# Reusing the last three output-weight chunks from the bound-scan buffer instead of loading them again, with schedule constants retuned

A Trainium2 kernel in Tile, reviewed for correctness before it was run.

## The reference

~~~python
import numpy as np
import jax
import jax.numpy as jnp
def _softmax(x, axis=-1):
    return jax.nn.softmax(x, axis=axis)
def _gelu(x):
    return jax.nn.gelu(x, approximate=True)
def _silu(x):
    return jax.nn.silu(x)
def _sigmoid(x):
    return jax.nn.sigmoid(x)
def _layernorm(x, axis=-1, eps=1e-05):
    m = jnp.mean(x, axis=axis, keepdims=True)
    v = jnp.var(x, axis=axis, keepdims=True)
    return (x - m) / jnp.sqrt(v + eps)
def _scatter_add(tgt, idx, src, axis=0):
    return tgt.at[idx].add(src)
def _segment_sum(src, seg, n):
    return jax.ops.segment_sum(src, seg, n)
kernel_name = 'mk_gnn_preln_d1_gnn_r8_733625'
def setup_inputs(seed: int=0):
    np.random.seed(seed)
    _w = jnp.asarray
    def _rec_inputs():
        import jax
        import jax.numpy as jnp
        _gk = jax.random.key(seed)
        x = -0.0005963 + 1.001 * jax.random.normal(jax.random.fold_in(_gk, 1), (384, 1024), jnp.float32)
        _s = jax.random.randint(jax.random.fold_in(_gk, 2), (3072,), 0, 384, jnp.int32)
        _d = jax.random.randint(jax.random.fold_in(_gk, 3), (3072,), 0, 384, jnp.int32)
        _loop = jnp.arange(384, dtype=jnp.int32)
        src = jnp.concatenate([_s, _d, _loop])
        dst = jnp.concatenate([_d, _s, _loop])
        _o = jnp.argsort(dst, stable=True)
        src = src[_o]
        dst = dst[_o]
        edge_type_5 = jax.random.randint(jax.random.fold_in(_gk, 12), (6528,), 0, 5, jnp.int32)
        return (x, src, dst, edge_type_5)
    x, src, dst, edge_type_5 = _rec_inputs()
    def _L0_gnn_setup():
        import jax, jax.numpy as jnp
        import numpy as np
        N = 384
        E = 12288
        IN_F = 1024
        OUT_F = 1024
        H = 16
        D = OUT_F // H
        NUM_ETYPES = 4
        def _build_mask(edge_index, edge_type, edge_type_weights, dtype):
            src, dst = (edge_index[0], edge_index[1])
            w = jax.nn.softplus(edge_type_weights)
            mask = jnp.full((N, N), -jnp.inf, dtype=dtype)
            mask = mask.at[src, dst].set(w[edge_type - 1])
            diag = jnp.diagonal(mask)
            idx = jnp.arange(N)
            mask = mask.at[idx, idx].set(jnp.where(jnp.isneginf(diag), w[3], diag))
            return mask
        key = jax.random.key(seed)
        ks = jax.random.split(key, 20)
        p = lambda k, shape: jax.random.normal(k, shape, dtype=jnp.float32) * 0.02
        return {'x': jax.random.normal(ks[0], (N, IN_F), dtype=jnp.float32), 'edge_index': jax.random.randint(ks[1], (2, E), 0, N), 'edge_type': jax.random.randint(ks[2], (E,), 1, NUM_ETYPES + 1), 'edge_type_weights': jnp.ones((NUM_ETYPES,), jnp.float32) + 0.1 * jax.random.normal(ks[3], (NUM_ETYPES,), dtype=jnp.float32), 'wq': p(ks[4], (OUT_F, IN_F)), 'bq': p(ks[5], (OUT_F,)), 'wk': p(ks[6], (OUT_F, IN_F)), 'bk': p(ks[7], (OUT_F,)), 'wv': p(ks[8], (OUT_F, IN_F)), 'bv': p(ks[9], (OUT_F,)), 'wiq': p(ks[10], (OUT_F, OUT_F)), 'biq': p(ks[11], (OUT_F,)), 'wik': p(ks[12], (OUT_F, OUT_F)), 'bik': p(ks[13], (OUT_F,)), 'wiv': p(ks[14], (OUT_F, OUT_F)), 'biv': p(ks[15], (OUT_F,)), 'wo': p(ks[16], (OUT_F, OUT_F)), 'bo': p(ks[17], (OUT_F,))}
    _L0_gnn_all = _L0_gnn_setup()
    _L0_gnn_in = {k: v for k, v in _L0_gnn_all.items() if k in ('edge_type_weights', 'wq', 'bq', 'wk', 'bk', 'wv', 'bv', 'wiq', 'biq', 'wik', 'bik', 'wiv', 'biv', 'wo', 'bo')}
    del _L0_gnn_all
    return {'x': x, 'src': src, 'dst': dst, 'edge_type_5': edge_type_5, 'L0_gnn_edge_type_weights': _L0_gnn_in['edge_type_weights'], 'L0_gnn_wq': _L0_gnn_in['wq'], 'L0_gnn_bq': _L0_gnn_in['bq'], 'L0_gnn_wk': _L0_gnn_in['wk'], 'L0_gnn_bk': _L0_gnn_in['bk'], 'L0_gnn_wv': _L0_gnn_in['wv'], 'L0_gnn_bv': _L0_gnn_in['bv'], 'L0_gnn_wiq': _L0_gnn_in['wiq'], 'L0_gnn_biq': _L0_gnn_in['biq'], 'L0_gnn_wik': _L0_gnn_in['wik'], 'L0_gnn_bik': _L0_gnn_in['bik'], 'L0_gnn_wiv': _L0_gnn_in['wiv'], 'L0_gnn_biv': _L0_gnn_in['biv'], 'L0_gnn_wo': _L0_gnn_in['wo'], 'L0_gnn_bo': _L0_gnn_in['bo']}
def reference(x, src, dst, edge_type_5, L0_gnn_edge_type_weights, L0_gnn_wq, L0_gnn_bq, L0_gnn_wk, L0_gnn_bk, L0_gnn_wv, L0_gnn_bv, L0_gnn_wiq, L0_gnn_biq, L0_gnn_wik, L0_gnn_bik, L0_gnn_wiv, L0_gnn_biv, L0_gnn_wo, L0_gnn_bo):
    import jax
    import jax.numpy as jnp
    def _L0_gnn_ref(x, edge_index, edge_type, edge_type_weights, wq, bq, wk, bk, wv, bv, wiq, biq, wik, bik, wiv, biv, wo, bo):
        import jax, jax.numpy as jnp
        import numpy as np
        N = 384
        E = 12288
        IN_F = 1024
        OUT_F = 1024
        H = 16
        D = OUT_F // H
        NUM_ETYPES = 4
        def _build_mask(edge_index, edge_type, edge_type_weights, dtype):
            src, dst = (edge_index[0], edge_index[1])
            w = jax.nn.softplus(edge_type_weights)
            mask = jnp.full((N, N), -jnp.inf, dtype=dtype)
            mask = mask.at[src, dst].set(w[edge_type - 1])
            diag = jnp.diagonal(mask)
            idx = jnp.arange(N)
            mask = mask.at[idx, idx].set(jnp.where(jnp.isneginf(diag), w[3], diag))
            return mask
        q = x @ wq.T + bq
        k = x @ wk.T + bk
        v = x @ wv.T + bv
        q2 = (q @ wiq.T + biq).reshape(N, H, D).transpose(1, 0, 2)
        k2 = (k @ wik.T + bik).reshape(N, H, D).transpose(1, 0, 2)
        v2 = (v @ wiv.T + biv).reshape(N, H, D).transpose(1, 0, 2)
        mask = _build_mask(edge_index, edge_type, edge_type_weights, x.dtype)
        scale = 1.0 / np.sqrt(D).astype(np.float32)
        scores = jnp.einsum('hnd,hmd->hnm', q2, k2) * scale + mask[None]
        attn = jax.nn.softmax(scores, axis=-1)
        out = jnp.einsum('hnm,hmd->hnd', attn, v2)
        out = out.transpose(1, 0, 2).reshape(N, OUT_F)
        return out @ wo.T + bo
    edge_index = jnp.stack([src, dst])
    h = jnp.maximum(_layernorm(x, axis=-1), 0.0)
    x = x + _L0_gnn_ref(h, edge_index, edge_type_5, L0_gnn_edge_type_weights, L0_gnn_wq, L0_gnn_bq, L0_gnn_wk, L0_gnn_bk, L0_gnn_wv, L0_gnn_bv, L0_gnn_wiq, L0_gnn_biq, L0_gnn_wik, L0_gnn_bik, L0_gnn_wiv, L0_gnn_biv, L0_gnn_wo, L0_gnn_bo)
    return x
_drawn_inputs = setup_inputs
def setup_inputs(seed=0):
    import zlib
    import numpy as np
    out = dict(_drawn_inputs(seed))
    spreads = {}
    factors = {'L0_gnn_edge_type_weights': 61.398,
     'L0_gnn_wq': 8.0,
     'L0_gnn_bq': 8.0,
     'L0_gnn_wk': 8.0,
     'L0_gnn_bk': 64.0,
     'L0_gnn_bv': 7.187,
     'L0_gnn_wiq': 8.0,
     'L0_gnn_biq': 35.58,
     'L0_gnn_wik': 8.0,
     'L0_gnn_bik': 64.0,
     'L0_gnn_biv': 4.526,
     'L0_gnn_bo': 2.887}
    for name, (base, spread) in spreads.items():
        noise = np.random.default_rng([zlib.crc32(name.encode()), seed]).standard_normal(out[name].shape)
        drawn = base * np.exp(spread * noise) if base else spread * noise
        out[name] = jnp.asarray(drawn.astype(out[name].dtype))
    for name, factor in factors.items():
        out[name] = (out[name] * factor).astype(out[name].dtype)
    return out
~~~

## The kernel before

This version passed the check below.

Parts that the change does not touch are left out, as marked.

~~~python
from contextlib import ExitStack
import concourse.bass as bass
import concourse.tile as tile
from concourse import mybir
from concourse.masks import make_identity
from concourse._compat import with_exitstack
F32 = mybir.dt.float32
F32R = mybir.dt.float32r
I32 = mybir.dt.int32
F16 = mybir.dt.float16
PSC = 1024.0
BF16 = mybir.dt.bfloat16
AF = mybir.ActivationFunctionType
OP = mybir.AluOpType
AX = mybir.AxisListType
N, D, NT, KT, NP = 384, 1024, 3, 8, 8
E = 6528
EC = E // 128
CELLS = N * N
EPS = 1e-5
P = dict(
    pre=11.98,
    rate=2.666,
    avlag=7,
    slack=0.6,
    act0=6.868,
    dve0=5.838,
    pool0=8.736,
    pb=6,
    lead=3,
    first=[7],
    gate=3.239,
    mll=3.154,
    ds=[0.0, -0.08, 0.0, 0.0, 0.0, 0.0, 0.0, 0.47, 0.47, 0.47, -0.35, 0.27, -0.35, 0.76, -0.35, -0.35, -0.35, -1.59,
        -0.2, -0.35, -0.59, -0.35, -0.36, 0.31],
    da=[1.19, 0.16, 1.23, 1.48, -0.3, -0.37, -0.37, -0.37],
    pool=[0, 1, 0, 1, 0, 1, 0, 1, 0, 1, 0, 1, 0, 1, 0, 1, 0, 1, 0, 1, 0, 1, 0, 1, 0, 0, 0, 1, 0, 1, 0, 1, 0, 0, 0,
        1, 0, 0, 0, 1, 0, 1, 0, 0, 0, 0, 0, 1],
    last=[5, 0, 2, 1, 3, 4, 6],
    sp=dict(row=5.6, bv=41.0, biv=55.55, turn=75.6, kb=88.0, v2t=111.14, gq=118.19, gk=126.86, ob=147.73),
    due=dict(v2l=1.03, ss=0.11, gkd=-2.65, lo=1.37),
    wait=0.08,
    late=0.336,
    dl=0.568,
    selat=3.916,
    selby=1.857,
)
@with_exitstack
def gnn_kernel(ctx: ExitStack, tc: tile.TileContext, x, edges, erows, etw, wq, wk, wv, wiq, wik, wiv, wo,
               bcol, bo, out):
    nc = tc.nc
    const = ctx.enter_context(tc.tile_pool(name="const", bufs=1))
    big = ctx.enter_context(tc.tile_pool(name="big", bufs=1))
    wpool = ctx.enter_context(tc.tile_pool(name="wpool", bufs=4))
    work = ctx.enter_context(tc.tile_pool(name="work", bufs=2))
    psum = ctx.enter_context(tc.tile_pool(name="psum", bufs=2, space=bass.MemoryType.PSUM))
    dram = ctx.enter_context(tc.tile_pool(name="dram", bufs=1, space=bass.MemoryType.DRAM))
    ctx.enter_context(tc.manual_schedule())
    ACT, DVE, POOL, SP = nc.scalar, nc.vector, nc.gpsimd, nc.sync
    EB = 6
    NTAB, RNG = 3, EC // 3
    JI = [0, 1, 3, 5, 8, 11, 14, RNG]
    WARM = (24, 6, 0)
    ON_POOL = {(j, o) for j in range(24) for o in range(2) if P["pool"][2 * j + o]}
    def bank(tag):
        return psum.tile([128, 512], F32, tag=tag, name=tag, bufs={"g": 3, "s": 4}.get(tag, 1))
    def gtile(tag):
        return big.tile([128, 2, KT, N], F32R, tag=tag, name=tag)
    chunks = [("v", m) for m in range(8)] + [("q", m) for m in range(8)]
    chunks += [("iv", k) for k in range(8)] + [("k", m) for m in range(8)]
    for p in range(8):
        chunks += [("iq", p), ("ik", p)]
    chunks += [("o", k) for k in range(8)]
    W = {"v": wv, "q": wq, "k": wk, "iq": wiq, "ik": wik, "iv": wiv, "o": wo}
    raw, whl = {}, {}
    NCH = len(chunks)
    def load(w):
        if w >= NCH:
            return
        n, m = chunks[w]
        raw[w] = wpool.tile([128, D], F32, tag="raw", name="raw", bufs=4)
        nc.sync.dma_start(raw[w], W[n][m])
    def weight_scale(w):
        n = chunks[w][0]
        if n in ("iq", "ik"):
            return u_w[n[1]]
        return {"iv": u_iv, "o": u_o}.get(n)
    def planes_of(w):
        if chunks[w][0] in ("v", "q", "k"):
            whl[w] = [wpool.tile([128, D], F32R, tag="whl", name="whl", bufs=8) for _ in range(2)]
        else:
            t = wpool.tile([128, 2, D], F16, tag="whl", name="whl", bufs=8)
            whl[w] = [t[:, 0, :], t[:, 1, :]]
    def split_hi(w, dve=False):
        if w >= NCH:
            return
        planes_of(w)
        sc = weight_scale(w)
        hi = whl[w][0]
        if sc is not None:
            if dve:
                nc.vector.tensor_scalar(hi, raw[w], sc, None, op0=OP.mult)
            else:
                nc.scalar.activation(hi, raw[w], AF.Copy, scale=sc)
        elif dve:
            nc.vector.tensor_copy(hi, raw[w])
        else:
            nc.scalar.activation(hi, raw[w], AF.Copy)
    def split_lo(w, eng=None):
        if w < NCH:
            hi, lo = whl[w]
            sc = weight_scale(w)
            if sc is not None:
                nc.vector.scalar_tensor_tensor(lo, raw[w], sc, hi, op0=OP.mult, op1=OP.subtract)
            else:
                (eng or nc.vector).tensor_tensor(lo, raw[w], hi.bitcast(F32), OP.subtract)
    scans = [("iv", m, 1) for m in range(8)] + [("k", m, 5) for m in range(8)] + [("iq", m, 2) for m in range(8)]
    scans += [("ik", m, 3) for m in range(8)] + [("o", m, 4) for m in range(8)]
    scan = big.tile([128, 3, D], F32, tag="g5", name="scan")
    def scan_load(i):
        SP.dma_start(scan[:, i % 3, :], W[scans[i][0]][scans[i][1]])
    def scan_sum(i):
        x, (n, m, j) = scan[:, i % 3, :], scans[i]
        ACT.activation(x, x, AF.Abs if n in ("iv", "o") else AF.Square, accum_out=l1[:, j, m:m + 1])
    def power(t, u, src):
        nc.vector.tensor_reduce(t, src, axis=AX.X, op=OP.max)
        nc.vector.tensor_scalar(t.bitcast(I32), t.bitcast(I32), 0x7F800000, None, op0=OP.bitwise_and)
        nc.vector.tensor_scalar(t, t, 1.0e-30, 2.0 ** -14, op0=OP.max, op1=OP.mult)
        nc.vector.reciprocal(u, t)
    def split(w, lo_eng=None):
        split_hi(w)
        split_lo(w, lo_eng)
    G3 = gtile("g3")
    xall = G3.bitcast(F32).rearrange("p a k n -> p (a k n)")
    xt = [xall[:, t * D:(t + 1) * D] for t in range(NT)]
    xn = [xall[:, (NT + t) * D:(NT + t + 1) * D] for t in range(NT)]
    ert = work.tile([128, N], F32, tag="e", name="er", bufs=EB)
    er = ert[:, :2 * EC].bitcast(I32)
    for t in range(NT):
        nc.sync.dma_start(xt[t], x[t * 128:(t + 1) * 128, :])
    nc.sync.dma_start(er, erows)
    load(0)
    ed = const.tile([128, 3 * EC], I32, name="ed")
    nc.sync.dma_start(ed, edges)
    load(1)
    bc = const.tile([128, 48], F32, name="bc")
    nc.sync.dma_start(bc, bcol)
    ew = const.tile([128, 4], F32, name="ew")
    nc.sync.dma_start(ew, etw.partition_broadcast(128))
    ident = const.tile([128, 128], F32, name="ident")
    make_identity(nc, ident)
    upper = const.tile([128, 128], F32, name="upper")
    small = const.tile([128, 48], F32, name="small")
    epsc, sq, dump = (small[:, c:c + 1] for c in range(3))
    w8, vmax = small[:, 4:16], small[:, 16:24]
    t_v, u_v, t_iv, u_iv, t_v2, u_v2, t_o, u_o, t_sum, u_sum, t_out = (small[:, c:c + 1] for c in range(24, 35))
    ones = small[:, 36:37].bitcast(BF16)[:, 0:1]
    bias_ao = small[:, 40:48]
    l1 = const.tile([128, 6, 9], F32, name="l1")
    l1h = l1.bitcast(BF16).rearrange("p a (c two) -> p a c two", two=2)[:, :, :, 1]
    nc.vector.memset(epsc, EPS / 4)
    nc.scalar.activation(sq, epsc, AF.Sqrt)
    edge = const.tile([128, 4, EC], F32, name="edge")
    key, cnt, val = (edge[:, c, :] for c in range(3))
    idx = edge[:, 3, :].bitcast(I32)
    tmpe = ed.bitcast(F32).rearrange("p (a c) -> p a c", a=3)
    tabs = [dram.tile([CELLS + 128, 1], F32, name=f"tab{g}") for g in range(NTAB)]
    ma = const.tile([128, NT, N], F32, name="ma")
    krow = dram.tile([EC, 128], F32, name="krow")
    mbt = {}
    hb = {}
    def mask_consts():
        nc.gpsimd.memset(upper, 1.0)
        nc.gpsimd.memset(ones, 1.0)
        nc.gpsimd.affine_select(upper, upper, pattern=[[1, 128]], compare_op=OP.is_gt, fill=0.0, base=0,
                                channel_multiplier=-1)
        nc.gpsimd.iota(dump.bitcast(I32), pattern=[[0, 1]], base=CELLS, channel_multiplier=1)
        nc.gpsimd.tensor_copy(w8[:, 8:9], dump.bitcast(I32))
        nc.gpsimd.memset(ma, 0.0)
    def mask_fill():
        nc.gpsimd.memset(ma, -3.0e38)
        for j in range(NT):
            nc.gpsimd.tensor_scalar(ma[:, j, j * 128:(j + 1) * 128], ident, 3.0e38, -3.0e38, op0=OP.mult, op1=OP.add)
    def table_clear(g):
        nc.sync.dma_start(tabs[g][:CELLS, :].rearrange("(p m) o -> p (m o)", p=128),
                          ma.rearrange("p t n -> p (t n)"))
    def mask_floats():
        nc.gpsimd.tensor_copy(ed.bitcast(F32), ed)
    def mask_keys():
        nc.gpsimd.tensor_scalar(tmpe[:, 0, :], tmpe[:, 0, :], float(N), None, op0=OP.mult)
        nc.gpsimd.tensor_tensor(key, tmpe[:, 0, :], tmpe[:, 1, :], OP.add)
    def softplus_a():
        nc.vector.tensor_scalar(w8[:, 0:4], ew, 0.0, None, op0=OP.max)
        nc.vector.scalar_tensor_tensor(w8[:, 4:8], ew, -1.0, ew, op0=OP.mult, op1=OP.min)
# ... lines 195 to 208 left out
    krt = work.tile([128, N], F32, tag="e", name="kr", bufs=EB)
# ... lines 210 to 216 left out
    PA = 6
    sc_order = [r * RNG + j for j in range(RNG) for r in range(NTAB)]
    def parts(g):
        return [(r * RNG + g * PA, min(r * RNG + (g + 1) * PA, (r + 1) * RNG)) for r in range(NTAB)]
    krv = {}
    def key_load(g, s):
        if s == 0:
            t = work.tile([128, 2, NT, N], F32, tag="pt", name="rows")
# ... lines 225 to 230 left out
    def mask_base():
        for j in range(NT):
            d = work.tile([128, 128], F32, tag="d", name="d", bufs=1)
# ... lines 234 to 236 left out
    def mask_detect(c):
        junk = work.tile([128, 128], mybir.dt.bfloat16, tag="junk", name="junk", bufs=2)
        nc.vector.scalar_tensor_tensor(junk, rows[c], key[:, c:c + 1], upper,
                                       op0=OP.is_equal, op1=OP.mult, accum_out=cnt[:, c:c + 1])
    def mask_index(j0, j1):
        k, n, i, t0 = (a.rearrange("p (r j) -> p r j", r=NTAB)[:, :, j0:j1] for a in (key, cnt, idx, tmpe[:, 0, :]))
# ... lines 243 to 249 left out
    def mask_load(g):
        if g % 2 == 0:
            mbt["t"] = work.tile([128, 2, NT, N], F32, tag="pt", name="mbs")
# ... lines 253 to 257 left out
    lnt = work.tile([128, N], F32, tag="e", name="lnt", bufs=EB)
    var, negm, root, vq, inv, rstd = (lnt[:, c:c + NT] for c in (4, 8, 12, 16, 20, 24))
    var = lnt[:, 1:2 * NT:2]
    rrow = work.tile([128, N], F32, tag="rb", name="rrow", bufs=1)
# ... lines 262 to 291 left out
    def ln_transpose(t):
        pss = []
        for half in range(2):
# ... lines 295 to 298 left out
            pss.append(ps)
        return pss
    def ln_hi(t, half, ps, eng=None):
        hi = hT[:, 0, half * 4:half * 4 + 4, t * 128:(t + 1) * 128]
        if eng is None:
            nc.scalar.activation(hi, ps.rearrange("p (k n) -> p k n", k=4), AF.Relu)
        else:
            eng.tensor_scalar(hi, ps.rearrange("p (k n) -> p k n", k=4), 0.0, None, op0=OP.max)
    def ln_lo(t, half, ps):
        hi = hT[:, 0, half * 4:half * 4 + 4, t * 128:(t + 1) * 128]
        lo = hT[:, 1, half * 4:half * 4 + 4, t * 128:(t + 1) * 128]
        nc.vector.scalar_tensor_tensor(lo, ps.rearrange("p (k n) -> p k n", k=4), 0.0, hi.bitcast(F32),
                                       op0=OP.max, op1=OP.subtract)
    def warm(n):
# ... lines 313 to 331 left out
    key_rows()
    load(2)
    load(3)
    for s in range(NTAB):
        key_load(0, s)
# ... lines 337 to 347 left out
    for c in (slice(0, 512), slice(512, D)):
        ACT.activation(whl[0][0][:, c], raw[0][:, c], AF.Copy)
    for c in (slice(0, 512), slice(512, D)):
        POOL.tensor_tensor(whl[0][1][:, c], raw[0][:, c], whl[0][0][:, c].bitcast(F32), OP.subtract)
    load(4)
    ln_hi(2, 0, p2[0], nc.vector)
    ln_hi(2, 1, p2[1])
# ... lines 355 to 367 left out
    mask_keys()
    def mm3(ps, lhi, llo, rhi, rlo, first, last):
        nc.tensor.matmul(ps, lhi, rhi, start=first, stop=False)
        nc.tensor.matmul(ps, lhi, rlo, start=False, stop=False)
        nc.tensor.matmul(ps, llo, rhi, start=False, stop=last)
    def colmm(ps, w, src, k):
        hi, lo = whl[w]
        mm3(ps[:, :N], hi[:, k * 128:(k + 1) * 128], lo[:, k * 128:(k + 1) * 128],
            src[:, 0, k, :], src[:, 1, k, :], k == 0, k == KT - 1)
    cols = const.tile([128, 64], F32, name="cols")
    ncol = [0]
    def col(n=1):
        c = ncol[0]
        ncol[0] += n
        return cols[:, c:c + n]
    GI = {"q": 2, "k": 3}
    top, t_p, u_p, u_w, t_g, u_g = ({n: col() for n in "qk"} for _ in range(6))
# ... lines 385 to 388 left out
    SMALL = 2.0 ** -10
    FS = {}
    def v_f(m):
        f = FS[m] = work.tile([128, N], F32, tag="e", name="f", bufs=EB)
        DVE.tensor_tensor(f, gps.pop(m)[:, :N], rrow, OP.mult)
    def v_e(m):
        ACT.activation(vF[:, m, :], FS[m], AF.Identity, bias=bc[:, 16 + m:17 + m])
        ACT.activation(FS.pop(m), vF[:, m, :], AF.Abs, accum_out=l1[:, 0, m:m + 1])
    def v_hi(k):
        ACT.activation(vT[:, 0, k, :], vF[:, k, :], AF.Copy, scale=u_v)
# ... lines 399 to 424 left out
    def bias_sums():
        for n, b, c in (("q", 24, 1.0), ("k", 32, 1.0), ("", 8, 1.0 / 32.0)):
            ACT.activation(jk8, bc[:, b:b + 8], AF.Square, scale=c, accum_out=l1[:, GI.get(n, 5), 8:9])
    def bound_sums(j, tag="s"):
        ps = bank(tag)
        nc.tensor.matmul(ps[:, 0:8], ones.to_broadcast([128, 128]), l1h[:, j, 0:8], start=True, stop=True)
        return ps[:, 0:8]
    def row_sums(j, tag):
        ps = bank(tag)
        nc.tensor.matmul(ps[:, 0:9], ones.to_broadcast([128, 128]), l1h[:, j, :], start=True, stop=True)
        return ps
    def k_bound():
        DVE.tensor_reduce(top["k"], hb["k"][:, 0:9], axis=AX.X, op=OP.add)
        root_over(top["k"], 32.0)
        plane_scale("k", 2.0 ** -8)
        rrk["t"] = work.tile([128, N], F32, tag="rk", name="rrk", bufs=1)
# ... lines 441 to 459 left out
    def k_f(m):
        f = FS[24 + m] = work.tile([128, N], F32, tag="e", name="f", bufs=EB)
        DVE.tensor_tensor(f, gps.pop(24 + m)[:, :N], rrk["t"], OP.mult)
    def k_hi(m):
        if not kT:
            k_home()
        ACT.activation(kT["t"][:, 0, m, :], FS[24 + m], AF.Identity, bias=bku[:, m:m + 1])
# ... lines 467 to 477 left out
    def q_f(m):
        f = FS[8 + m] = work.tile([128, N], F32, tag="e", name="f", bufs=EB)
        DVE.tensor_tensor(f, gps.pop(8 + m)[:, :N], rrow, OP.mult)
    vhl, accs = {}, []
    def iv_mm(k, i):
        if k == 0:
            accs.append(bank("ssssag"[i]))
        hi, lo = whl[16 + k]
        t, h = divmod(i, 2)
        mm3(accs[i], vT[:, 0, k, t * 128:(t + 1) * 128], vT[:, 1, k, t * 128:(t + 1) * 128],
            hi[:, h * 512:(h + 1) * 512], lo[:, h * 512:(h + 1) * 512], k == 0, k == KT - 1)
    def v2_early():
        tv = work.tile([128, 512], F32, tag="tv", name="tv", bufs=1)
# ... lines 491 to 505 left out
    def v2_parts(i):
        t, h = divmod(i, 2)
        if not vhl:
            vhl["t"] = big.tile([128, NT, 2 * NP, 2, 64], F16, tag="g4", name="vhl")
        return (vhl["t"][:, t, h * 8:h * 8 + 8, s, :] for s in range(2)), accs[i].rearrange("p (a b) -> p a b", a=8)
    def v2_hi(i):
        (hi, lo), a = v2_parts(i)
        ACT.activation(hi, a, AF.Copy, scale=u_v2)
    def v2_lo(i):
        (hi, lo), a = v2_parts(i)
        DVE.scalar_tensor_tensor(lo, a, u_v2, hi, op0=OP.mult, op1=OP.subtract)
    G3q = gtile("g3").rearrange("p a k n -> p (a k n)")
    qF = G3q.bitcast(F32)[:, 0:KT * N].rearrange("p (k n) -> p k n", k=KT)
    qT = G3q.bitcast(F16)[:, 2 * KT * N:].rearrange("p (a k n) -> p a k n", a=2, k=KT)
    h1 = {}
    def o_home():
# ... lines 522 to 524 left out
        h1["xb"] = [res[:, t, :] for t in range(NT)]
    bob = scan[:, 2, :]
    W0, WO, J = 32, NCH - 8, 24
    qk2, gps, oacc, ptv = {}, {}, {}, []
    sps, es, sts, pls, avs = {}, {}, {}, {}, {}
    TERMS = ((0, 0), (1, 0), (0, 1))
    OT = [(0, 0, 512), (0, 512, D), (1, 0, 512), (1, 512, D), (2, 0, 512), (2, 512, 768), (2, 768, D)]
    tasks, alloc, frees = {}, {}, {}
    end = {("lo", 0): 0.0, ("lo", 1): 5.3, ("hi", 2): 3.1, ("hi", 1): 2.1, ("load", 4): 6.8, "keys": 7.2}
    def task(name, eng, dur, fn, deps=(), lag=0.2, takes="", frees_at=None):
        tasks[name] = (eng, dur, fn, [d for d in deps if d in tasks or d in end], lag)
        alloc[name] = takes.split()
        frees[name] = frees_at or []
    def pt_setup():
        for _ in range(2):
            f = work.tile([128, 2 * NT * N], F32, tag="pt", name="pt").bitcast(F16)
            ptv.extend(f[:, j * 6 * N:(j + 1) * 6 * N].rearrange("p (c n) -> p c n", c=6) for j in range(2))
    def chunk_mm(c, k):
        if k == 0:
            gps[c] = bank("g")
        if c == 1:
            steps = [(0, b, q) for q in range(KT) for b in range(2)] + [(1, 0, q) for q in range(KT)]
            for a, b, q in steps[3 * k:3 * k + 3]:
                nc.tensor.matmul(gps[c][:, :N], whl[1][a][:, q * 128:(q + 1) * 128], hT[:, b, q, :],
                                 start=(a == b == q == 0), stop=(a == 1 and q == KT - 1))
            return
        colmm(gps[c], c, {"iq": qT, "ik": kT.get("t")}.get(chunks[c][0], hT), k)
    def qk_hi(c):
        n, p = chunks[c]
        g = n[1]
        t = qk2[g, p] = work.tile([128, 2, N], F16, tag=g + "2", name=g + "2", bufs=3)
# ... lines 556 to 570 left out
    def do_ttr(j, o):
        if o == 0:
            sts[j] = work.tile([128, 6], F32, tag="st", name="st", bufs=6)
            es[j] = {}
        es[j][o] = work.tile([128, N], F32, tag="e", name="e", bufs=EB)
        DVE.tensor_tensor_reduce(es[j][o], sps[j][o][:, :N], ma[:, j % 3, :], nscale, 3.0e38, OP.add, OP.min,
                                 sts[j][:, o:o + 1])
    def do_exp(j, o):
        ACT.activation(es[j][o], es[j][o], AF.Exp, bias=sts[j][:, o:o + 1], scale=-1.0, accum_out=sts[j][:, 2 + o:3 + o])
    def recip(j):
        DVE.reciprocal(sts[j][:, 4:6], sts[j][:, 2:4])
    def rscale(j):
        DVE.tensor_scalar(sts[j][:, 4:6], sts[j][:, 4:6], PSC, None, op0=OP.mult)
    def do_norm(j, o):
        POOL.tensor_tensor(es[j][o], es[j][o], sts[j][:, 4 + o:5 + o].to_broadcast([128, N]), OP.mult)
    def do_hi(j, o):
        pls[j, o] = work.tile([128, 2, N], F16, tag="pp", name="pp", bufs=PB)
        if (j, o) in ON_POOL:
            ACT.activation(pls[j, o][:, 0, :], es[j][o], AF.Copy)
        else:
            ACT.activation(pls[j, o][:, 0, :], es[j][o], AF.Copy, scale=sts[j][:, 4 + o:5 + o])
    def do_lo(j, o):
        if (j, o) in ON_POOL:
            POOL.tensor_tensor(pls[j, o][:, 1, :], es[j][o], pls[j, o][:, 0, :], OP.subtract)
        else:
            DVE.scalar_tensor_tensor(pls[j, o][:, 1, :], es[j][o], sts[j][:, 4 + o:5 + o], pls[j, o][:, 0, :],
                                     op0=OP.mult, op1=OP.subtract)
    def do_turn(j, o):
        p, t = divmod(j, 3)
        SP.dma_start_transpose(ptv[(2 * p + o) % 4][:, :, t * 128:(t + 1) * 128],
                               pls.pop((j, o)).rearrange("p a n -> p (a n)"))
    def do_av(p):
        ps = avs[p] = bank("a")
        for k in range(3):
            for j, (sv, sp) in enumerate(TERMS):
                for o in range(2):
                    h = 2 * p + o
                    nc.tensor.matmul(ps[o * 64:o * 64 + 64, :N], vhl["t"][:, k, h, sv, :], ptv[h % 4][:, 3 * sp + k, :],
                                     start=(k == 0 and j == 0), stop=(k == 2 and j == 2))
    def ao_hi(p):
        ACT.activation(h1["ao"][:, 0, p, :], avs[p][:, :N], AF.Identity, bias=bias_ao[:, p:p + 1])
    def ao_lo(p):
        DVE.scalar_tensor_tensor(h1["ao"][:, 1, p, :], avs.pop(p)[:, :N], bias_ao[:, p:p + 1], h1["ao"][:, 0, p, :],
                                 op0=OP.add, op1=OP.subtract)
    def omm(a, k):
        t, c0, c1 = OT[a]
        if k == 0:
            oacc[a] = bank("ssggssg"[a])
        hh, ll = (z[:, c0:c1] for z in whl[WO + k])
        mm3(oacc[a][:, :c1 - c0], h1["ao"][:, 0, k, t * 128:(t + 1) * 128],
            h1["ao"][:, 1, k, t * 128:(t + 1) * 128], hh, ll, k == 0, k == KT - 1)
    def finish(a):
        t, c0, c1 = OT[a]
        y = h1["xb"][t][:, c0:c1]
        DVE.scalar_tensor_tensor(y, oacc[a][:, :c1 - c0], t_out, y, op0=OP.mult, op1=OP.add)
        (ACT if a == P["last"][-1] else SP).dma_start(out[t * 128:(t + 1) * 128, c0:c1], y)
    def residual(i):
        t, h = divmod(i, 2)
        c = slice(h * 512, h * 512 + 512)
        POOL.tensor_tensor(h1["xb"][t][:, c], h1["xb"][t][:, c], bob[:, c], OP.add)
    def out_bound():
        power(t_o, u_o, hb["o"])
        DVE.tensor_tensor(t_out, t_out, t_o, OP.mult)
    PB = P["pb"]
    RING = {"g": 3, "s": 4, "a": 1, "e": EB, "w": 8, "pp": PB, "q2": 3, "k2": 3}
    ring = {t: [] for t in RING}
    ring["e"] = [[], [], ["row"]]
    ring["w"] = [[("mm", c, 7)] for c in (0, 0, 1, 1, 2, 2)]
    def final(c):
        return "mm", c, 5 if chunks[c][0] == "iv" else 7
    def planes_tasks(c):
        n = chunks[c][0]
        if c >= 5:
            task(("load", c), "SP", 1.46, lambda: load(c), [("lo", c - 4), ("load", c - 1)], 0.95)
        if c >= 3:
            task(("hi", c), "ACT", 0.95 if n in "vqk" else 1.04, lambda: split_hi(c),
                 [("load", c), ("hi", c - 1), {"iv": "bivd", "iq": "gqd", "ik": "gkd", "o": "obd"}.get(n, "")], 0.2,
                 "w w" if n in "vqk" else "w", [final(c)] if n != "o" else ["never"])
        if c >= 2:
            task(("lo", c), "DVE", 1.2, lambda: split_lo(c), [("hi", c)])
    def chunk0():
        gps[0] = ps = bank("g")
        for a, b, ks, (n0, n1) in ((0, 0, range(KT), (0, 256)), (0, 0, range(KT), (256, N)), (1, 0, range(4), (0, N)),
                                   (0, 1, range(4), (0, N)), (1, 0, range(4, KT), (0, N)), (0, 1, range(4, KT), (0, N))):
            for k in ks:
                nc.tensor.matmul(ps[:, n0:n1], whl[0][a][:, k * 128:(k + 1) * 128], hT[:, b, k, n0:n1],
                                 start=(a == b == k == n0 == 0), stop=(b == 1 and k == KT - 1))
    def evict(c):
        n, m = chunks[c]
        return ("qlo", c) if n in ("iq", "ik") else (n + "f", m)
    def chunk_tasks(c):
        n, m = chunks[c]
        planes_tasks(c)
        before = final(c - 1) if c else ""
        if c == 0:
            task(("mm", 0, 7), "PE", 4.2, chunk0, [("lo", 0)], 0.2, "g", [evict(0)])
        elif n == "iv":
            for i in range(6):
                task(("mm", c, i), "PE", 0.64, lambda i=i: iv_mm(m, i),
                     [("lo", c), ("vlo", m), before] if i == 0 else [("mm", c, i - 1)], 0.2,
                     "ssssag"[i] if m == 0 else "", [("v2l", i) if i < 5 else "early"])
        else:
            for k in range(KT):
                task(("mm", c, k), "PE", 0.511 if c < 32 else 0.481, lambda k=k: chunk_mm(c, k),
                     [("lo", c), before] if k == 0 else [("mm", c, k - 1)], 0.2, "" if k else "g", [evict(c)])
    def pe_sums(name, bankname, fn, deps, users):
        task(name, "PE", 0.1, fn, deps, 0.3, bankname, users)
    DJ = [NTAB * j for j in JI]
    task("spc", "DVE", 0.2, softplus_c)
    for i in range(5):
        task(("mval", i), "POOL", 0.75 if i else 0.5, lambda i=i: mask_value(i), ["spc", ("mval", i - 1)])
    task("bs", "ACT", 0.6, bias_sums)
    for c in range(16):
        chunk_tasks(c)
        m = c % 8
        if c == 1:
            pe_sums("row", "s", ln_row, [("mm", 1, 0)], ["rowc"])
            task("rowc", "ACT", 0.4, ln_row_out, ["row"])
        if c < 3:
            task(("clear", c), "SP", 1.7, lambda c=c: table_clear(c), (), 0.95)
    for i in range(40):
        task(("sl", i), "SP", 1.46, lambda i=i: scan_load(i), [("ss", i - 3), ("sl", i - 1)], 0.95)
        task(("ss", i), "ACT", 1.05, lambda i=i: scan_sum(i), [("sl", i), ("ss", i - 1)])
    for m in range(8):
        task(("vf", m), "DVE", 0.48, lambda m=m: v_f(m), [("mm", m, 7), "rowc", ("vf", m - 1)], 0.2, "e", [("va", m)])
        task(("va", m), "ACT", 1.15, lambda m=m: v_e(m), [("vf", m)])
    tasks["hi", 4][3].append("rowc")
    tasks["lo", 4][3].extend([("vf", 0), ("vf", 1)])
    pe_sums("bv", "s", lambda: hb.update(v=bound_sums(0)), [("va", 7)], ["bvd"])
    task("bvd", "DVE", 0.5, lambda: power(t_v, u_v, hb["v"]), ["bv"])
    pe_sums("biv", "s", lambda: hb.update(iv=bound_sums(1)), [("ss", 7)], ["bivd"])
    task("bivd", "DVE", 0.5, lambda: power(t_iv, u_iv, hb["iv"]), ["biv"])
    for k in range(8):
        task(("vhi", k), "ACT", 0.5, lambda k=k: v_hi(k), ["bvd"])
        task(("vlo", k), "DVE", 0.58, lambda k=k: v_lo(k), [("vhi", k)])
    for m in range(8):
        task(("qf", m), "DVE", 0.48, lambda m=m: q_f(m), [("mm", 8 + m, 7), ("vf", 7), ("qf", m - 1)], 0.2, "e", [("qe", m)])
        task(("qe", m), "ACT", 0.52, lambda m=m: q_e(m), [("qf", m)])
        task(("qx", m), "DVE", 0.45, lambda m=m: q_max(m), [("qe", m)])
    task("qt", "DVE", 0.1, q_top, [("qx", m) for m in range(8)])
    pe_sums("turn", "g", lambda: turned("turn", top["q"]), ["qt"], ["turnd"])
    task("turnd", "DVE", 0.9, q_turned, ["turn"])
    for k in range(8):
        task(("Qhi", k), "ACT", 0.5, lambda k=k: q_hi(k), ["turnd"])
        task(("Qlo", k), "DVE", 0.58, lambda k=k: q_lo(k), [("Qhi", k)])
    for c in range(16, 24):
        chunk_tasks(c)
# ... lines 718 to 720 left out
    for i in range(6):
        task(("vm", i), "DVE", 0.55, lambda i=i: v2_max(i), [("mm", 23, i), "early"])
    task("vtop", "DVE", 0.5, v2_top, [("vm", i) for i in range(6)] + ["bvd", "bivd"])
    pe_sums("v2t", "g", lambda: turned("v2", t_v2), ["vtop"], ["v2d"])
    task("v2d", "DVE", 0.9, v2_scale, ["v2t"])
# ... lines 726 to 728 left out
    for c in range(24, 32):
# ... lines 730 to 733 left out
        task(("kl", m), "DVE", 0.58, lambda m=m: k_lo(m), [("ke", m)])
    pe_sums("gq", "s", lambda: hb.update(q=row_sums(2, "s")), [("ss", 23), "bs", "turnd"], ["gqd"])
    task("gqd", "DVE", 1.1, lambda: g_scale("q", hb["q"]), ["gq"])
    pe_sums("gk", "s", lambda: hb.update(gk=row_sums(3, "s")), [("ss", 31), "bs", "kbd"], ["gkd"])
    task("gkd", "DVE", 1.1, lambda: g_scale("k", hb["gk"]), ["gk", "gqd"])
    task("ccd", "DVE", 0.35, common_scale, ["gkd"])
    pe_sums("ob", "s", lambda: hb.update(o=bound_sums(4)), [("ss", 39), "v2d"], ["obd"])
    task("obd", "DVE", 0.6, out_bound, ["ob"])
    for i in range(EC):
        g = i // (PA * NTAB)
        if i % (PA * NTAB) == 0 and g:
            for r in range(NTAB):
                task(("kload", g, r), "SP", 1.2, lambda g=g, r=r: key_load(g, r), [("det", 17) if g == 2 else ""], 0.95)
# ... lines 747 to 757 left out
    for g in range(NTAB):
        task(("ml", g), "POOL", 0.8, lambda g=g: mask_load(g), [("sc", EC - 1), ("det", EC - 1)], P["mll"])
        tasks["ml", g][3].append(("sd", EC - NTAB + g))
    for g in range(NTAB):
# ... lines 762 to 769 left out
    for p in range(8):
        for n in ("iq", "ik"):
            c = W0 + 2 * p + (n == "ik")
            chunk_tasks(c)
            for k in range(KT):
                tasks["mm", c, k][3].append(("Qlo" if n == "iq" else "kl", k))
            task(("qhi", c), "ACT", 0.5, lambda c=c: qk_hi(c), [("mm", c, 7)], 0.2, n[1] + "2", [("S", 3 * p + 2)])
            task(("qlo", c), "DVE", 0.53, lambda c=c: qk_lo(c), [("qhi", c)])
# ... lines 778 to 803 left out
    OFROM = [[("S", J - 1)], [("o", 0, 0)], [("mm", 47, 0)], [("o", 2, 0)], [("o", 1, 0)], [("o", 4, 0)], [("o", 3, 0)]]
    for k in range(8):
        planes_tasks(WO + k)
        for a in range(7):
# ... lines 808 to 810 left out
            if k == 7:
                task(("fin", a), "DVE", 0.67 if a < 5 else 0.42, lambda a=a: finish(a),
                     [("o", a, 7), "obd", ("res", 2 * OT[a][0] + (a > 4) + (a in (1, 3)))], 2.0)
    at, now = {}, 0.0
    for c in range(W0):
        for n in [n for n in tasks if n[0] == "mm" and n[1] == c]:
            at[n] = now
            now += tasks[n][1]
    for n, a in P["sp"].items():
        at[n] = a
    TB = now
# ... lines 822 to 824 left out
    LAST, LEAD = P["last"], P["lead"]
# ... lines 826 to 830 left out
    for p in range(8):
        at["av", p] = TB + P["pre"] + (3 * p + P["avlag"] + 0.5) * P["rate"] + P["da"][p]
    for i, a in enumerate(LAST):
        at["o", a, 6], at["o", a, 7] = now + 2 * i - (100 if i < LEAD else 0), now + 2 * i + 1
# ... lines 835 to 839 left out
    users = {n: [] for n in tasks}
    for n, t in tasks.items():
        for d in t[3]:
            if d in users:
                users[d].append(n)
        if n[0] in ("sc", "ml"):
            users["sc", n[1] - 3 if n[0] == "sc" else EC - NTAB + n[1]].append(n) if n[0] == "ml" or n[1] > 2 else None
    for tag, size in RING.items():
        order = [(n, i) for n in (pe if tag in "gsa" else tasks) for i, x in enumerate(alloc[n]) if x == tag]
        hist = list(ring[tag]) + [[frees[n][i]] if len(frees[n]) > i else [] for n, i in order]
# ... lines 850 to 855 left out
    def needed(n):
        if n not in due:
            eng, dur, _, _, lag = tasks[n]
            due[n] = 0.0
            far = n[0] == "sc"
            d = min([needed(u) - (4.6 if far and u != ("sc", n[1] + 1) else 0 if tasks[u][0] == eng else lag)
                     for u in users[n]], default=now) - dur
            k = "elo" if n[0] == "lo" and len(n) == 3 else n[0] if isinstance(n, tuple) else n
            due[n] = min(d, at.get(n, d)) + P["due"].get(k, 0.0)
        return due[n]
    import sys
    sys.setrecursionlimit(20000)
    def port(n, eng):
        return eng == "POOL" and n[0] != "sc" or eng == "DVE" and n[0] in ("lo", "ms", "sel", "vlo", "Qlo", "kl", "det")
    FIRST = [("av", p) for p in P["first"]]
    free = {"PE": 0.0, "ACT": P["act0"], "DVE": P["dve0"], "POOL": P["pool0"], "SP": 2.5, "port": 0.0, "DMA": 6.8}
    left = dict(tasks)
    while left:
        best = None
        for n, (eng, dur, _, deps, lag) in left.items():
            if not all(d in end for d in deps):
                continue
            start = max([free[eng], free["port"] if port(n, eng) else 0.0])
            for d in deps:
                e = tasks.get(d, ("", 0, 0, 0, 0.0))
                start = max(start, end[d] + (0 if e[0] == eng else e[4] + (P["slack"] if eng == "PE" else P["late"] + (P["dl"] if n[0] == "ss" else 0.0) if e[0] == "SP" else P["wait"])))
            if eng == "SP" and 0 < dur and n[0] != "turn":
                start = max(start, free["DMA"] - P["gate"])
            if n[0] == "sel":
                start = max(start, TB + P["selat"] + n[1] * P["selby"])
            ok = True
            for i, tag in enumerate(alloc[n]):
# ... lines 888 to 897 left out
        if best is None:
            raise ValueError(str([(n, [d for d in left[n][3] if d not in end], alloc[n]) for n in list(left)[:12]]))
        (start, _), n = best
        eng, dur, fn, _, lag = left.pop(n)
        end[n] = free[eng] = start + dur
        if port(n, eng):
            free["port"] = end[n]
        if eng == "SP" and 0 < dur and n[0] != "turn":
            free["SP"] = start + 0.48
            end[n] = free["DMA"] = max(free["DMA"], start + 1.1) + dur
# ... lines 908 to 912 left out
def kernel(x, src, dst, edge_type_5, L0_gnn_edge_type_weights, L0_gnn_wq, L0_gnn_bq, L0_gnn_wk, L0_gnn_bk,
# ... lines 914 to 918 left out
    def rows(w):
        return np.ascontiguousarray(np.asarray(w).reshape(8, 128, 8, 128).transpose(0, 3, 2, 1)).reshape(8, 128, 1024)
    def cols(w):
        return np.ascontiguousarray(np.asarray(w).T).reshape(8, 128, 1024)
    ins = {
        "x": np.asarray(x),
# ... lines 925 to 938 left out
    for name, a in ins.items():
        arrays[f"in_{name}_dram"] = a
        args.append(nc.dram_tensor(f"in_{name}_dram", a.shape, mybir.dt.from_np(a.dtype), kind="ExternalInput").ap())
    args.append(nc.dram_tensor("out_0_dram", (N, D), F32, kind="ExternalOutput").ap())
    with tile.TileContext(nc) as tc:
        gnn_kernel(tc, *args)
    r = run_bass_kernel_spmd(nc, [arrays], core_ids=[0])
    return r.results[0]["out_0_dram"]
~~~

## The change

The bound scan already brings every chunk of `wo` into SBUF to sum absolute values, and the weight pipeline later loads the same chunks again. This version keeps the last three scanned chunks, output chunks 5 to 7, in the three slots of `scan` and points `raw[53..55]` at them, so three weight loads disappear. Their absolute-value pass writes to a bf16 scratch tile, which leaves the weights intact for the hi/lo split. The list scheduler's constants are retuned for the lighter DMA load.

~~~diff
--- before.py
+++ after.py
@@ -24,27 +24,27 @@
     avlag=7,
     slack=0.6,
     act0=6.868,
     dve0=5.838,
-    pool0=8.736,
+    pool0=8.162,
     pb=6,
     lead=3,
     first=[7],
-    gate=3.239,
-    mll=3.154,
+    gate=3.216,
+    mll=3.43,
     ds=[0.0, -0.08, 0.0, 0.0, 0.0, 0.0, 0.0, 0.47, 0.47, 0.47, -0.35, 0.27, -0.35, 0.76, -0.35, -0.35, -0.35, -1.59,
         -0.2, -0.35, -0.59, -0.35, -0.36, 0.31],
-    da=[1.19, 0.16, 1.23, 1.48, -0.3, -0.37, -0.37, -0.37],
+    da=[1.19, 0.16, 1.23, 1.06, -0.3, -0.37, 0.38, 0.38],
     pool=[0, 1, 0, 1, 0, 1, 0, 1, 0, 1, 0, 1, 0, 1, 0, 1, 0, 1, 0, 1, 0, 1, 0, 1, 0, 0, 0, 1, 0, 1, 0, 1, 0, 0, 0,
         1, 0, 0, 0, 1, 0, 1, 0, 0, 0, 0, 0, 1],
-    last=[5, 0, 2, 1, 3, 4, 6],
+    last=[5, 0, 4, 2, 3, 1, 6],
     sp=dict(row=5.6, bv=41.0, biv=55.55, turn=75.6, kb=88.0, v2t=111.14, gq=118.19, gk=126.86, ob=147.73),
     due=dict(v2l=1.03, ss=0.11, gkd=-2.65, lo=1.37),
     wait=0.08,
     late=0.336,
     dl=0.568,
     selat=3.916,
-    selby=1.857,
+    selby=1.99,
 )
 @with_exitstack
 def gnn_kernel(ctx: ExitStack, tc: tile.TileContext, x, edges, erows, etw, wq, wk, wv, wiq, wik, wiv, wo,
                bcol, bo, out):
@@ -77,8 +77,10 @@
     def load(w):
         if w >= NCH:
             return
         n, m = chunks[w]
+        if w in KEPT:
+            return
         raw[w] = wpool.tile([128, D], F32, tag="raw", name="raw", bufs=4)
         nc.sync.dma_start(raw[w], W[n][m])
     def weight_scale(w):
         n = chunks[w][0]
@@ -116,13 +118,18 @@
                 (eng or nc.vector).tensor_tensor(lo, raw[w], hi.bitcast(F32), OP.subtract)
     scans = [("iv", m, 1) for m in range(8)] + [("k", m, 5) for m in range(8)] + [("iq", m, 2) for m in range(8)]
     scans += [("ik", m, 3) for m in range(8)] + [("o", m, 4) for m in range(8)]
     scan = big.tile([128, 3, D], F32, tag="g5", name="scan")
+    KEPT = {NCH - 3 + i: 37 + i for i in range(3)}
     def scan_load(i):
         SP.dma_start(scan[:, i % 3, :], W[scans[i][0]][scans[i][1]])
+        for c, j in KEPT.items():
+            if j == i:
+                raw[c] = scan[:, i % 3, :]
     def scan_sum(i):
         x, (n, m, j) = scan[:, i % 3, :], scans[i]
-        ACT.activation(x, x, AF.Abs if n in ("iv", "o") else AF.Square, accum_out=l1[:, j, m:m + 1])
+        y = work.tile([128, D], BF16, tag="jv", name="jv", bufs=1) if i in KEPT.values() else x
+        ACT.activation(y, x, AF.Abs if n in ("iv", "o") else AF.Square, accum_out=l1[:, j, m:m + 1])
     def power(t, u, src):
         nc.vector.tensor_reduce(t, src, axis=AX.X, op=OP.max)
         nc.vector.tensor_scalar(t.bitcast(I32), t.bitcast(I32), 0x7F800000, None, op0=OP.bitwise_and)
         nc.vector.tensor_scalar(t, t, 1.0e-30, 2.0 ** -14, op0=OP.max, op1=OP.mult)
@@ -639,13 +646,13 @@
     def final(c):
         return "mm", c, 5 if chunks[c][0] == "iv" else 7
     def planes_tasks(c):
         n = chunks[c][0]
-        if c >= 5:
+        if c >= 5 and c not in KEPT:
             task(("load", c), "SP", 1.46, lambda: load(c), [("lo", c - 4), ("load", c - 1)], 0.95)
         if c >= 3:
             task(("hi", c), "ACT", 0.95 if n in "vqk" else 1.04, lambda: split_hi(c),
-                 [("load", c), ("hi", c - 1), {"iv": "bivd", "iq": "gqd", "ik": "gkd", "o": "obd"}.get(n, "")], 0.2,
+                 [("sl", KEPT[c]) if c in KEPT else ("load", c), ("hi", c - 1), {"iv": "bivd", "iq": "gqd", "ik": "gkd", "o": "obd"}.get(n, "")], 0.2,
                  "w w" if n in "vqk" else "w", [final(c)] if n != "o" else ["never"])
         if c >= 2:
             task(("lo", c), "DVE", 1.2, lambda: split_lo(c), [("hi", c)])
     def chunk0():
~~~

## The check

The check is the build for the chip, then a run in the instruction-level simulator with its race detector on. The run must end, and the outputs must be finite and agree with the reference within bounds. The ways it can end:

A. it passes
B. a data race: two accesses to the same memory (SBUF, PSUM or DRAM) that nothing orders, a PSUM bank conflict among them
C. a semaphore race: a wait that different increments can meet, or an increment or clear that is not ordered with a wait and can change what the wait sees
D. deadlock or hang: instructions wait on each other for ever, whether the build finds the cycle, the simulator stops, or the run times out
E. NaN or inf turns up in an output or on the way
F. wrong values: finite, but they differ from the reference by more than the check allows
G. a read of memory that was never written or still holds another tile's data, or an access out of bounds
H. the build refuses the kernel: no space, an operand or instruction that the hardware rules do not allow, or a check of the builder such as low-precision accumulation
I. the chip stops the program with an error

## The review, before the run

**Index mapping: safe.** There are 8+8+8+8+16+8 = 56 chunks, so `KEPT = {53: 37, 54: 38, 55: 39}`. Chunks 53 to 55 are `("o", 5..7)`, and scans 37 to 39 are `("o", 5..7, 4)`. Both paths read the same `W["o"][m]`, and the shapes agree at `[128, D]` F32.

**Weights preserved through the sum: safe.** The old `ACT.activation(x, x, AF.Abs, ...)` would have destroyed the signs. The new `y` redirects the output to `jv` for i in 37..39. `accum_out` stays in F32 `l1`, so a bf16 elementwise output costs no meaningful precision. The result only feeds a power-of-two bound. `mask_detect` already uses a bf16 scratch output with an F32 accumulator.

**Order of load and split: safe.** `("hi", c)` now depends on `("sl", KEPT[c])`, and those tasks are registered before `planes_tasks(WO + k)`. It also depends on `obd`, hence on `("ss", 39)`. `raw[c]` is therefore set before `split_hi` runs. Tile sees the DMA write and the ACT and DVE reads on one tile and adds the waits.

**Ring of raw buffers: safe.** Loads 53 to 55 vanish and no later load depends on them. `task()` filters out missing dependencies.

**Space: probably safe.** `jv` costs at most 2 KiB per partition. The visible pools total roughly 205 KiB, against about 208 KiB usable, although some tiles are hidden.

**Lifetime of the three scan slots: doubtful.** Scans 37, 38 and 39 land in slots `i % 3` = 1, 2 and 0. Scan 40 does not exist, so no later scan overwrites them.

Slot 2 has a second owner, however: `bob = scan[:, 2, :]`. The output bias is loaded there and then read by `residual`. Before the change slot 2 was dead after `("ss", 38)`. Now it must hold chunk 54 (`o`, 6) until `split_lo(54)` has read it. The diff adds no dependency from the bias load to `("lo", 54)` and does not move `bob`.

Timing estimate:
- `("ss", 39)` must finish before `ob`, placed at 147.73.
- `hi(54)` needs a `w` slot. The ring holds 8 and the F16 chunks take one slot each, so it waits for the planes of chunk 46, freed by `("mm", 46, 7)`.
- Chunk 46 is `iq` of pair 7. With `TB` about 130, `pre` 12 and three steps of 2.666 per pair, that is near 190 to 195.
- Slot 2 must therefore stay untouched for some 45 µs after the scan ends.

The list scheduler appears to take the earliest startable task first, then the due time. SP has gaps in this window, because weight loads are throttled by `("lo", c - 4)`. A bias load that waits only for the scan would go out well before 190.

The bias and residual tasks must be registered before the `fin` tasks that name `("res", ...)`. That appears to be before `planes_tasks(WO + k)` creates `("lo", 54)`. Naming `("lo", 54)` there would be dropped silently by `if d in tasks or d in end`.

Tile follows emission order. If the bias DMA is emitted before `hi(54)`, the DMA waits for the scan's read and the split waits for the DMA. There is no race, NaN or stale-tile report. The split simply scales 128 copies of `bo` as the weights of input rows 768 to 895.

With `bo` near 0.058 and attention outputs near 0.3, the replaced term is about 0.3 × 11 × 0.058 ≈ 0.2 per output. The true term is about 0.07. That is a finite error far above what a two-plane split allows. If the DMA falls between `hi(54)` and `lo(54)`, the low plane is wrong instead.

The only escape is a hidden dependency that already places the bias load after `lo(54)`. The bias load itself lies in an omitted part, so this stays open.

**Retuned constants.** `gate`, `mll`, `da`, `last` and `selby` only reorder emission. `last` is still a permutation of 0..6 ending in 6. Tile derives the waits from the emitted order.

**Least trusted place:** slot 2 of `scan`, shared by `raw[54]` and `bob`.

A 0.27, B 0.02, C 0.005, D 0.02, E 0.01, F 0.61, G 0.02, H 0.04, I 0.005

Forecast: F

## The result

The version gave wrong values.

~~~text
output 0 (384, 1024): relative error 2.699e-01 (under 2e-2 is asked for); farthest at (259, 974): -2.5827202796936035 for -0.6607792973518372
~~~

## Why

The evidence points to two owners of slot 2 of `scan`.

`KEPT = {NCH - 3 + i: 37 + i for i in range(3)}` with 56 chunks is {53: 37, 54: 38, 55: 39}. In `scan_load`, `raw[c] = scan[:, i % 3, :]` places them in slots 1, 2 and 0. So `raw[54]`, output chunk 6, is `scan[:, 2, :]`.

The unchanged line `bob = scan[:, 2, :]` uses the same bytes for the output bias, which `residual` adds. Until now slot 2 was free once `("ss", 38)` had run. Now it must hold weights until `split_lo(54)` has read them.

Chunk 54's hi plane needs a place in the `w` ring of 8, so it waits for chunk 46, the `iq` chunk of the last pair. The diff adds no edge from `("lo", 54)` to the bias load. The line that issues that load is left out. The old version passed with an in-place `AF.Abs` on slot 2, so there the load came after `("ss", 38)`.

An order that would give the message is:
1. Scan 38 brings the weights into slot 2 and is summed.
2. The bias DMA overwrites slot 2.
3. The split of chunk 54 reads the bias as weights.

Each access is ordered with the next on the same tile, so no race and no stale-tile read is reported.

Whether the DMA lands before `hi(54)` or between `hi(54)` and `lo(54)` hardly matters. `split_lo` computes `raw * sc - hi`, so the two planes add up to the scaled bias in both cases.

The output then contains bo[j] · S_n, where S_n is the sum of 128 attention outputs of node n, in place of a true term near 0.07.
- Typical size: `bo` has deviation 2.887 × 0.02 ≈ 0.058. With attention outputs near 0.3, S_n is about 3.4 and the false term about 0.2. Outputs are near 1, so the expected relative error is about 0.2. The tool reports 0.270.
- Largest error: |bo| reaches about 0.19 over 1024 columns and |S_n| about 10 over 384 nodes, a product near 1.9. The report is -2.583 for -0.661, an error of 1.92.

The opposite mix-up, weights taken as the bias, would give errors of only about 0.06.

No repair is shown. A small one is to keep only the slots that no printed line reuses: `KEPT = {NCH - 3: 37, NCH - 1: 39}` (not run). Chunk 54 is then loaded as before into its own `raw` tile, and its missing `("load", 53)` dependency is dropped by the filter in `task`. This removes the overlap with `bob`.

Two other ways, also not run, are a separate tile for `bob`, if there is room, or an edge from `("lo", 54)` to the bias load. If that edge is passed to `task`, `("lo", 54)` must be registered first, since `task` drops unknown names.

No printed line reads the bf16 `jv` tile; the sums go to F32 `l1` through `accum_out`, and `power` turns their bound into a power of two. The constants (`pool0`, `gate`, `mll`, `da`, `last`, `selby`) change only emission order. The `jv` tile cannot well account for an error of this size, and a changed order can do so only where an edge is missing, as it is here between `("lo", 54)` and the bias load.

Not settled: the exact moment of the bias load, and whether left-out lines also touch slots 0 or 1 of `scan`.

## On a chip

Yes. The overwrite is an ordered sequence of DMA and engine accesses, so a chip running the emitted order would also use the bias as weights and return finite wrong outputs without an error. This rests on the code; no chip run is shown.

## The review in hindsight

The review forecast F and named the cause. The deciding step was "Slot 2 has a second owner": it reduced `i % 3` to a slot for each kept scan, searched for other names of that slot, and noticed that no edge to `("lo", 54)` had been added. Counting the `w` ring back to chunk 46 showed that the slot had to survive long after the scan. Its estimate of about 0.2 per output fits the measured 0.27.

One statement is true but stops short: "If the DMA falls between `hi(54)` and `lo(54)`, the low plane is wrong instead". `lo` is computed as `raw * sc - hi`, so overwriting `raw` between the two makes hi plus lo equal the bias again. The output error is nearly the same in both cases, so the result cannot tell them apart.

## What to carry to other kernels

When a change keeps data in a scratch buffer beyond its old last use, list every name that aliases each slot, reduce the indices to slot numbers, and compare the new last read with the next write by any alias. Automatic dependency tracking orders accesses in the order they are emitted, so an overwrite emitted too early is race-free and still wrong. In a list scheduler the extended lifetime needs its own edge to the next writer, or storage that the next writer does not use, and an edge named before its task is registered may be dropped silently.
